# Software-pipelined schedule for the DLRM tower: the MLP layers of tile t-1 are interleaved with the transposes and Gram products of tile t, and the split of the last half tile is removed

A Trainium2 kernel in raw Bass, reviewed for correctness before it was run.

## The reference

~~~python
import numpy as np
import jax
import jax.numpy as jnp
def _softmax(x, axis=-1):
    return jax.nn.softmax(x, axis=axis)
def _gelu(x):
    return jax.nn.gelu(x, approximate=True)
def _silu(x):
    return jax.nn.silu(x)
def _sigmoid(x):
    return jax.nn.sigmoid(x)
def _layernorm(x, axis=-1, eps=1e-05):
    m = jnp.mean(x, axis=axis, keepdims=True)
    v = jnp.var(x, axis=axis, keepdims=True)
    return (x - m) / jnp.sqrt(v + eps)
def _scatter_add(tgt, idx, src, axis=0):
    return tgt.at[idx].add(src)
def _segment_sum(src, seg, n):
    return jax.ops.segment_sum(src, seg, n)
kernel_name = 'mk_dlrm_tower_d1_rec_r8_4da8f4'
def setup_inputs(seed: int=0):
    np.random.seed(seed)
    _w = jnp.asarray
    def _rec_inputs():
        import jax
        import jax.numpy as jnp
        _tk = jax.random.key(seed)
        ids = jnp.stack([jax.random.randint(jax.random.fold_in(_tk, 200 + f), (512,), 0, v, jnp.int32) for f, v in enumerate([12500, 1250, 12500, 1000, 1250, 1250, 1000, 1250, 12500, 12500, 1250, 12500, 125000, 1250, 1250, 1000, 1250, 1250, 1000, 1000, 12500, 1250, 1250, 12500, 12500, 1000])], axis=1)
        tbl_0 = 0.05 * jax.random.normal(jax.random.fold_in(_tk, 500 + 0), (12500, 128), jnp.float32)
        tbl_1 = 0.05 * jax.random.normal(jax.random.fold_in(_tk, 500 + 1), (1250, 128), jnp.float32)
        tbl_2 = 0.05 * jax.random.normal(jax.random.fold_in(_tk, 500 + 2), (12500, 128), jnp.float32)
        tbl_3 = 0.05 * jax.random.normal(jax.random.fold_in(_tk, 500 + 3), (1000, 128), jnp.float32)
        tbl_4 = 0.05 * jax.random.normal(jax.random.fold_in(_tk, 500 + 4), (1250, 128), jnp.float32)
        tbl_5 = 0.05 * jax.random.normal(jax.random.fold_in(_tk, 500 + 5), (1250, 128), jnp.float32)
        tbl_6 = 0.05 * jax.random.normal(jax.random.fold_in(_tk, 500 + 6), (1000, 128), jnp.float32)
        tbl_7 = 0.05 * jax.random.normal(jax.random.fold_in(_tk, 500 + 7), (1250, 128), jnp.float32)
        tbl_8 = 0.05 * jax.random.normal(jax.random.fold_in(_tk, 500 + 8), (12500, 128), jnp.float32)
        tbl_9 = 0.05 * jax.random.normal(jax.random.fold_in(_tk, 500 + 9), (12500, 128), jnp.float32)
        tbl_10 = 0.05 * jax.random.normal(jax.random.fold_in(_tk, 500 + 10), (1250, 128), jnp.float32)
        tbl_11 = 0.05 * jax.random.normal(jax.random.fold_in(_tk, 500 + 11), (12500, 128), jnp.float32)
        tbl_12 = 0.05 * jax.random.normal(jax.random.fold_in(_tk, 500 + 12), (125000, 128), jnp.float32)
        tbl_13 = 0.05 * jax.random.normal(jax.random.fold_in(_tk, 500 + 13), (1250, 128), jnp.float32)
        tbl_14 = 0.05 * jax.random.normal(jax.random.fold_in(_tk, 500 + 14), (1250, 128), jnp.float32)
        tbl_15 = 0.05 * jax.random.normal(jax.random.fold_in(_tk, 500 + 15), (1000, 128), jnp.float32)
        tbl_16 = 0.05 * jax.random.normal(jax.random.fold_in(_tk, 500 + 16), (1250, 128), jnp.float32)
        tbl_17 = 0.05 * jax.random.normal(jax.random.fold_in(_tk, 500 + 17), (1250, 128), jnp.float32)
        tbl_18 = 0.05 * jax.random.normal(jax.random.fold_in(_tk, 500 + 18), (1000, 128), jnp.float32)
        tbl_19 = 0.05 * jax.random.normal(jax.random.fold_in(_tk, 500 + 19), (1000, 128), jnp.float32)
        tbl_20 = 0.05 * jax.random.normal(jax.random.fold_in(_tk, 500 + 20), (12500, 128), jnp.float32)
        tbl_21 = 0.05 * jax.random.normal(jax.random.fold_in(_tk, 500 + 21), (1250, 128), jnp.float32)
        tbl_22 = 0.05 * jax.random.normal(jax.random.fold_in(_tk, 500 + 22), (1250, 128), jnp.float32)
        tbl_23 = 0.05 * jax.random.normal(jax.random.fold_in(_tk, 500 + 23), (12500, 128), jnp.float32)
        tbl_24 = 0.05 * jax.random.normal(jax.random.fold_in(_tk, 500 + 24), (12500, 128), jnp.float32)
        tbl_25 = 0.05 * jax.random.normal(jax.random.fold_in(_tk, 500 + 25), (1000, 128), jnp.float32)
        _rk = jax.random.fold_in(_tk, 7)
        r_dense_features = -0.000520686 + 1.00062 * jax.random.normal(jax.random.fold_in(_rk, 101), (512, 128), jnp.float32)
        W_top1 = 0.0405887 * jax.random.normal(jax.random.fold_in(_tk, 801), (607, 512), jnp.float32)
        W_top2 = 0.0441942 * jax.random.normal(jax.random.fold_in(_tk, 802), (512, 256), jnp.float32)
        W_top3 = 0.0625 * jax.random.normal(jax.random.fold_in(_tk, 803), (256, 1), jnp.float32)
        b_top1 = jnp.zeros((512,), jnp.float32)
        b_top2 = jnp.zeros((256,), jnp.float32)
        return (r_dense_features, ids, tbl_0, tbl_1, tbl_2, tbl_3, tbl_4, tbl_5, tbl_6, tbl_7, tbl_8, tbl_9, tbl_10, tbl_11, tbl_12, tbl_13, tbl_14, tbl_15, tbl_16, tbl_17, tbl_18, tbl_19, tbl_20, tbl_21, tbl_22, tbl_23, tbl_24, tbl_25, W_top1, b_top1, W_top2, b_top2, W_top3)
    r_dense_features, ids, tbl_0, tbl_1, tbl_2, tbl_3, tbl_4, tbl_5, tbl_6, tbl_7, tbl_8, tbl_9, tbl_10, tbl_11, tbl_12, tbl_13, tbl_14, tbl_15, tbl_16, tbl_17, tbl_18, tbl_19, tbl_20, tbl_21, tbl_22, tbl_23, tbl_24, tbl_25, W_top1, b_top1, W_top2, b_top2, W_top3 = _rec_inputs()
    def _L0_rec_setup():
        import jax, jax.numpy as jnp
        import numpy as np
        NUM_SPARSE = 26
        EMBED_DIM = 128
        BATCH = 2048
        key = jax.random.key(seed)
        k1, k2 = jax.random.split(key)
        dense_features = jax.random.normal(k1, (BATCH, EMBED_DIM), dtype=jnp.float32)
        sparse_features = jax.random.normal(k2, (BATCH, NUM_SPARSE, EMBED_DIM), dtype=jnp.float32)
        return {'dense_features': dense_features, 'sparse_features': sparse_features}
    _L0_rec_all = _L0_rec_setup()
    _L0_rec_in = {k: v for k, v in _L0_rec_all.items() if k in ()}
    del _L0_rec_all
    return {'r_dense_features': r_dense_features, 'ids': ids, 'tbl_0': tbl_0, 'tbl_1': tbl_1, 'tbl_2': tbl_2, 'tbl_3': tbl_3, 'tbl_4': tbl_4, 'tbl_5': tbl_5, 'tbl_6': tbl_6, 'tbl_7': tbl_7, 'tbl_8': tbl_8, 'tbl_9': tbl_9, 'tbl_10': tbl_10, 'tbl_11': tbl_11, 'tbl_12': tbl_12, 'tbl_13': tbl_13, 'tbl_14': tbl_14, 'tbl_15': tbl_15, 'tbl_16': tbl_16, 'tbl_17': tbl_17, 'tbl_18': tbl_18, 'tbl_19': tbl_19, 'tbl_20': tbl_20, 'tbl_21': tbl_21, 'tbl_22': tbl_22, 'tbl_23': tbl_23, 'tbl_24': tbl_24, 'tbl_25': tbl_25, 'W_top1': W_top1, 'b_top1': b_top1, 'W_top2': W_top2, 'b_top2': b_top2, 'W_top3': W_top3}
def reference(r_dense_features, ids, tbl_0, tbl_1, tbl_2, tbl_3, tbl_4, tbl_5, tbl_6, tbl_7, tbl_8, tbl_9, tbl_10, tbl_11, tbl_12, tbl_13, tbl_14, tbl_15, tbl_16, tbl_17, tbl_18, tbl_19, tbl_20, tbl_21, tbl_22, tbl_23, tbl_24, tbl_25, W_top1, b_top1, W_top2, b_top2, W_top3):
    import jax
    import jax.numpy as jnp
    def _L0_rec_ref(dense_features, sparse_features):
        import jax, jax.numpy as jnp
        import numpy as np
        NUM_SPARSE = 26
        EMBED_DIM = 128
        BATCH = 2048
        F = NUM_SPARSE + 1
        combined = jnp.concatenate([dense_features[:, None, :], sparse_features], axis=1)
        interactions = jnp.einsum('bfd,bgd->bfg', combined, combined)
        iu, ju = jnp.triu_indices(F, k=1)
        interactions_flat = interactions[:, iu, ju]
        return jnp.concatenate([dense_features, interactions_flat], axis=1)
    e = jnp.stack([tbl_0[ids[:, 0]], tbl_1[ids[:, 1]], tbl_2[ids[:, 2]], tbl_3[ids[:, 3]], tbl_4[ids[:, 4]], tbl_5[ids[:, 5]], tbl_6[ids[:, 6]], tbl_7[ids[:, 7]], tbl_8[ids[:, 8]], tbl_9[ids[:, 9]], tbl_10[ids[:, 10]], tbl_11[ids[:, 11]], tbl_12[ids[:, 12]], tbl_13[ids[:, 13]], tbl_14[ids[:, 14]], tbl_15[ids[:, 15]], tbl_16[ids[:, 16]], tbl_17[ids[:, 17]], tbl_18[ids[:, 18]], tbl_19[ids[:, 19]], tbl_20[ids[:, 20]], tbl_21[ids[:, 21]], tbl_22[ids[:, 22]], tbl_23[ids[:, 23]], tbl_24[ids[:, 24]], tbl_25[ids[:, 25]]], axis=1)
    z = _L0_rec_ref(r_dense_features, e)
    z = z.reshape(z.shape[0], -1)
    h = jnp.concatenate([z, r_dense_features], axis=1)
    h = jnp.maximum(h @ W_top1 + b_top1, 0.0)
    h = jnp.maximum(h @ W_top2 + b_top2, 0.0)
    y = h @ W_top3
    return y
_drawn_inputs = setup_inputs
def setup_inputs(seed=0):
    import zlib
    import numpy as np
    out = dict(_drawn_inputs(seed))
    spreads = {'b_top1': (0.0, 0.1), 'b_top2': (0.0, 0.1)}
    factors = {}
    for name, (base, spread) in spreads.items():
        noise = np.random.default_rng([zlib.crc32(name.encode()), seed]).standard_normal(out[name].shape)
        drawn = base * np.exp(spread * noise) if base else spread * noise
        out[name] = jnp.asarray(drawn.astype(out[name].dtype))
    for name, factor in factors.items():
        out[name] = (out[name] * factor).astype(out[name].dtype)
    return out
~~~

## The kernel before

This version passed the check below.

~~~python
import concourse.bass as bass
from concourse import mybir
from contextlib import ExitStack
F32 = mybir.dt.float32
BF16 = mybir.dt.bfloat16
I32 = mybir.dt.int32
U32 = mybir.dt.uint32
ALU = mybir.AluOpType
ACT = mybir.ActivationFunctionType
P = 128
BATCH = 512
EMBED = 128
TABLE_ROWS = [12500, 1250, 12500, 1000, 1250, 1250, 1000, 1250, 12500, 12500, 1250, 12500, 125000,
              1250, 1250, 1000, 1250, 1250, 1000, 1000, 12500, 1250, 1250, 12500, 12500, 1000]
SPARSE = len(TABLE_ROWS)
FEATURES = SPARSE + 1
HIDDEN1 = 512
HIDDEN2 = 256
TILE = 128
TILES = BATCH // TILE
HALF = TILE // 2
HOT = 4
HOT_ROWS = min(TABLE_ROWS)
HOT_TABLES = [f for f in range(SPARSE) if TABLE_ROWS[f] == HOT_ROWS][:HOT]
COLD_TABLES = [f for f in range(SPARSE) if f not in HOT_TABLES]
HOT_BLOCKS = -(-HOT_ROWS // P)
HOT_PARTS = HOT_ROWS // HOT_BLOCKS
assert HOT_BLOCKS * HOT_PARTS == HOT_ROWS and len(HOT_TABLES) == HOT
SPLITS = 3
KEPT = 1 + HOT
GATHERS = len(COLD_TABLES) * HALF // P
PER_GATHER = P // HALF
SLOTS = 32
QUAD = 4
UNITS = 2
UNIT = HALF // UNITS
QUADS = UNIT // QUAD
COLS = FEATURES - 1
PAIR_TILES = -(-COLS // QUAD)
N1 = HIDDEN1 // P
N2 = HIDDEN2 // P
BANK = 512
GROUPS = [range(g, min(g + BANK // P, GATHERS)) for g in range(0, GATHERS, BANK // P)]
def pieces_of_last_half():
    ends = [HOT + PER_GATHER * (group[-1] + 1) for group in GROUPS]
    return [([0], 0, ends[0]), (list(range(1, len(GROUPS))), ends[0], COLS)]
def dlrm_tower(nc, table, ids, table_base, hot_tables, hot_ids, hot_row, dense_t, identity, w_pairs,
               w_dense_a, w_dense_b, b_top1, w_top2, b_top2, w_top3, out):
    with ExitStack() as ctx:
        def sbuf(name, shape, dtype=F32):
            return ctx.enter_context(nc.sbuf_tensor(name, shape, dtype))
        def psum(name, columns):
            return ctx.enter_context(nc.psum_tensor(name, [P, columns], F32))
        def sem(name):
            return ctx.enter_context(nc.semaphore(name))
        ids_sb = sbuf("ids_sb", [P, TILES * 2, GATHERS], I32)
        base_sb = sbuf("base_sb", [P, GATHERS], I32)
        rows = sbuf("rows", [P, TILES * 2, GATHERS], I32)
        hot_ids_sb = sbuf("hot_ids_sb", [HOT_PARTS, TILES, HOT, TILE], I32)
        hot_row_sb = sbuf("hot_row_sb", [HOT_PARTS, HOT_BLOCKS], I32)
        hot_rest = sbuf("hot_rest", [HOT_PARTS, HOT, HOT_BLOCKS, EMBED])
        hot_split = [sbuf(f"hot_split{i}", [HOT_PARTS, HOT, HOT_BLOCKS, EMBED], BF16) for i in range(SPLITS)]
        one_hot = sbuf("one_hot", [HOT_PARTS, HOT, HOT_BLOCKS, TILE], BF16)
        kept = sbuf("kept", [P, KEPT, BATCH])
        gathered = [sbuf(f"gathered{h}", [P, GATHERS, EMBED]) for h in range(2)]
        features_t = [sbuf(f"features_t{h}", [P, HALF, SLOTS]) for h in range(2)]
        ident_sb = sbuf("ident_sb", [P, P])
        pairs = sbuf("pairs", [P, PAIR_TILES, TILE])
        w_pairs_sb = sbuf("w_pairs_sb", [P, PAIR_TILES, HIDDEN1])
        w_dense_in = sbuf("w_dense_in", [P, 2, HIDDEN1])
        w_dense = sbuf("w_dense", [P, HIDDEN1])
        w2_sb = sbuf("w2_sb", [P, N1, HIDDEN2])
        w3_sb = sbuf("w3_sb", [P, N2])
        b1_sb = sbuf("b1_sb", [P, N1])
        b2_sb = sbuf("b2_sb", [P, N2])
        h1 = sbuf("h1", [P, N1, TILE])
        h2 = sbuf("h2", [P, N2, TILE])
        y_row = sbuf("y_row", [1, BATCH])
        ps_turn = [psum(f"ps_turn{k}", BANK) for k in range(2)]
        ps_gram = [psum(f"ps_gram{u}", QUADS * P) for u in range(UNITS)]
        ps_mlp = [psum(f"ps_mlp{k}", BANK) for k in range(2)]
        ids_loaded = sem("ids_loaded")
        hot_row_loaded = sem("hot_row_loaded")
        hot_ids_loaded = [sem(f"hot_ids_loaded{i}") for i in range(2)]
        hot_loaded = [sem(f"hot_loaded{k}") for k in range(HOT)]
        dense_loaded = sem("dense_loaded")
        ident_loaded = sem("ident_loaded")
        w_dense_loaded = sem("w_dense_loaded")
        w1_loaded = sem("w1_loaded")
        w2_loaded = sem("w2_loaded")
        bias_loaded = sem("bias_loaded")
        slots_zeroed = sem("slots_zeroed")
        w_dense_ready = sem("w_dense_ready")
        rows_ready = sem("rows_ready")
        high_ready = sem("high_ready")
        rest_ready = sem("rest_ready")
        middle_ready = sem("middle_ready")
        low_ready = sem("low_ready")
        one_hot_ready = sem("one_hot_ready")
        hot_read = sem("hot_read")
        hot_kept = sem("hot_kept")
        arrived = [[sem(f"arrived{h}_{g}") for g in range(len(GROUPS))] for h in range(2)]
        turned = [sem(f"turned{h}") for h in range(2)]
        kept_placed = sem("kept_placed")
        placed_dve = sem("placed_dve")
        placed_act = sem("placed_act")
        gram_done = [sem(f"gram_done{u}") for u in range(UNITS)]
        pairs_dve = [sem(f"pairs_dve{u}") for u in range(UNITS)]
        pairs_act = [sem(f"pairs_act{u}") for u in range(UNITS)]
        h1_sum = [sem(f"h1_sum{k}") for k in range(2)]
        h1_ready = [sem(f"h1_ready{k}") for k in range(2)]
        h2_sum = [sem(f"h2_sum{k}") for k in range(2)]
        h2_ready = [sem(f"h2_ready{k}") for k in range(2)]
        y_sum = sem("y_sum")
        y_ready = sem("y_ready")
        stored = sem("stored")
        block = ctx.enter_context(nc.Block())
        last_tile = TILES - 1
        def number(h, g):
            return h * len(GROUPS) + g
        def is_last(t):
            return isinstance(t, int) and t == last_tile
        def reused(engine, semaphore, uses):
            if not (isinstance(uses, int) and uses == 0):
                engine.wait_ge(semaphore, uses)
        def place_group(copy, h, g):
            first, n = PER_GATHER * GROUPS[g][0], PER_GATHER * len(GROUPS[g])
            return copy(features_t[h][:, :, KEPT + first:KEPT + first + n],
                        ps_turn[number(h, g) % 2][:, 0:n * HALF].rearrange("p (f s) -> p s f", s=HALF))
        def place_pairs(copy, h, u, samples, lo=0, hi=COLS):
            for j in samples:
                for j2 in range(QUAD):
                    n, q = len(range(lo + j2, hi, QUAD)), lo // QUAD
                    at = h * HALF + u * UNIT + j
                    dst = pairs[32 * j2:32 * j2 + 32, q:q + n, at:at + UNIT - QUAD + 1:QUAD]
                    src = ps_gram[u][32 * j:32 * j + 32, :].rearrange("p (i c) -> p i c", c=P)
                    c = j * COLS + lo + j2
                    last = copy(dst.rearrange("p q i -> p i q"), src[:, :, c:c + QUAD * (n - 1) + 1:QUAD])
            return last
        @block.sync
        def _(sp):
            sp.dma_start(ids_sb[:, :], ids).then_inc(ids_loaded, 16)
            sp.dma_start(base_sb[:, :], table_base).then_inc(ids_loaded, 16)
            sp.dma_start(hot_row_sb[:, :], hot_row).then_inc(hot_row_loaded, 16)
            for k in range(HOT):
                sp.dma_start(hot_rest[:, k], hot_tables[k]).then_inc(hot_loaded[k], 16)
            sp.dma_start(w_dense_in[:, 0, :], w_dense_a).then_inc(w_dense_loaded, 16)
            sp.dma_start(w_dense_in[:, 1, :], w_dense_b).then_inc(w_dense_loaded, 16)
            sp.dma_start(w_pairs_sb[:, :, :], w_pairs).then_inc(w1_loaded, 16)
            sp.dma_start(w2_sb[:, :, :], w_top2).then_inc(w2_loaded, 16)
            sp.dma_start(w3_sb[:, :], w_top3).then_inc(w2_loaded, 16)
            sp.wait_ge(y_ready, TILES)
            sp.dma_start(out, y_row[:, :]).then_inc(stored, 16)
            sp.wait_ge(stored, 16)
        @block.gpsimd
        def _(pool):
            pool.wait_ge(rows_ready, 1)
            for t in range(TILES):
                for h in range(2):
                    for g, group in enumerate(GROUPS):
                        if t >= 1:
                            pool.wait_ge(turned[h], (t - 1) * len(GROUPS) + g + 1)
                        for k in group:
                            pool.indirect_dma_start(
                                out=gathered[h][:, k, :], out_offset=None, in_=table,
                                in_offset=bass.IndirectOffsetOnAxis(
                                    ap=rows[:, 2 * t + h, k:k + 1].bitcast(U32), axis=0),
                            ).then_inc(arrived[h][g], 16)
        @block.tensor
        def _(pe):
            def read_hot(t):
                pe.wait_ge(one_hot_ready, (t + 1) * HOT)
                for k in range(HOT):
                    if isinstance(t, int) and t == 0:
                        pe.wait_ge(low_ready, k + 1)
                    for i in range(SPLITS):
                        for b in range(HOT_BLOCKS):
                            last = nc.tensor.matmul(
                                ps_mlp[1][:, k * TILE:(k + 1) * TILE], hot_split[i][:, k, b, :],
                                one_hot[:, k, b, :], start=(i == 0 and b == 0),
                                stop=(i == SPLITS - 1 and b == HOT_BLOCKS - 1))
                last.then_inc(hot_read, 1)
            def turn(t, h, g):
                group, n = GROUPS[g], number(h, g)
                pe.wait_ge(arrived[h][g], (t + 1) * (16 * len(group)))
                reused(pe, (placed_dve, placed_act)[n % 2], t * len(GROUPS) + n // 2)
                for i, k in enumerate(group):
                    last = nc.tensor.transpose(ps_turn[n % 2][:, i * P:(i + 1) * P],
                                               gathered[h][:, k, :], ident_sb[:, :])
                last.then_inc(turned[h], 1)
            def gram(t, h, done, last_group, lo=0, hi=COLS):
                n = number(h, last_group) + 1
                pe.wait_ge(placed_dve, t * len(GROUPS) + (n + 1) // 2)
                pe.wait_ge(placed_act, t * len(GROUPS) + n // 2)
                pe.wait_ge(kept_placed, t * 2 + h + 1)
                for u in range(UNITS):
                    reused(pe, pairs_dve[u], done)
                    reused(pe, pairs_act[u], done)
                    for i in range(QUADS):
                        s = u * UNIT + i * QUAD
                        dst = ps_gram[u][:, i * P:i * P + QUAD * COLS].rearrange("p (s c) -> p s c", c=COLS)
                        last = nc.tensor.matmul(
                            dst[:, :, lo:hi], features_t[h][:, s:s + QUAD, :].rearrange("p s f -> p (s f)"),
                            features_t[h][:, s:s + QUAD, 1 + lo:1 + hi], start=True, stop=True)
                    last.then_inc(gram_done[u], 1)
            def first_layer(t, at, width, tiles, done, first, last_part):
                if first:
                    pe.wait_ge(w_dense_ready, 1)
                    pe.wait_ge(w1_loaded, 16)
                    pe.wait_ge(dense_loaded, 16)
                    reused(pe, y_ready, t)
                pe.wait_ge(pairs_dve[UNITS - 1], done)
                pe.wait_ge(pairs_act[UNITS - 1], done)
                for n in range(N1):
                    if n == N1 // 2 and first and not is_last(t):
                        pe.wait_ge(hot_kept, t + 2)
                    dst = ps_mlp[n // 2][:, (n % 2) * TILE + at:(n % 2) * TILE + at + width]
                    cols = slice(n * P, (n + 1) * P)
                    if 0 in tiles:
                        nc.tensor.matmul(dst, w_dense[:, cols], kept[:, 0, bass.ds(t * TILE + at, width)],
                                         start=(first and n % 2 == 0), stop=False, skip_group_check=True)
                    for q in tiles:
                        last = nc.tensor.matmul(dst, w_pairs_sb[:, q, cols], pairs[:, q, at:at + width],
                                                start=False, stop=(q == PAIR_TILES - 1), skip_group_check=True)
                    if n % 2 == 1 and last_part:
                        last.then_inc(h1_sum[n // 2], 1)
            def upper_layers(t):
                pe.wait_ge(h1_ready[0], t + 1)
                pe.wait_ge(w2_loaded, 32)
                pe.wait_ge(h1_ready[1], t + 1)
                for n in range(N2):
                    for k in range(N1):
                        last = nc.tensor.matmul(ps_mlp[n][:, 0:TILE], w2_sb[:, k, n * P:(n + 1) * P], h1[:, k, :],
                                                start=(k == 0), stop=(k == N1 - 1))
                    last.then_inc(h2_sum[n], 1)
                pe.wait_ge(h2_ready[0], t + 1)
                pe.wait_ge(h2_ready[1], t + 1)
                for k in range(N2):
                    last = nc.tensor.matmul(ps_mlp[0][0:1, 0:TILE], w3_sb[:, k:k + 1], h2[:, k, :],
                                            start=(k == 0), stop=(k == N2 - 1))
                last.then_inc(y_sum, 1)
            def tile(t):
                for h in range(2):
                    for g in range(len(GROUPS)):
                        turn(t, h, g)
                    gram(t, h, t * 2 + h, len(GROUPS) - 1)
                read_hot(t + 1)
                first_layer(t, 0, TILE, range(PAIR_TILES), t * 2 + 2, True, True)
                upper_layers(t)
            read_hot(0)
            pe.wait_ge(ident_loaded, 16)
            pe.wait_ge(slots_zeroed, 3)
            tile(0)
            with pe.Fori(1, last_tile) as t:
                tile(t)
            t, done = last_tile, 2 * last_tile
            for g in range(len(GROUPS)):
                turn(t, 0, g)
            gram(t, 0, done, len(GROUPS) - 1)
            first_layer(t, 0, HALF, range(PAIR_TILES), done + 1, True, False)
            for i, (groups, lo, hi) in enumerate(pieces_of_last_half()):
                for g in groups:
                    turn(t, 1, g)
                gram(t, 1, done + 1 + i, groups[-1], lo, hi)
                first_layer(t, HALF, HALF, range(lo // QUAD, -(-hi // QUAD)), done + 2 + i, False, hi == COLS)
            upper_layers(t)
        @block.vector
        def _(dve):
            def make_one_hot(t):
                for k in range(HOT):
                    wanted = hot_ids_sb[:, bass.ds(t, 1), k, :].to_broadcast([HOT_PARTS, HOT_BLOCKS, TILE])
                    held = hot_row_sb[:, :].unsqueeze(2).to_broadcast([HOT_PARTS, HOT_BLOCKS, TILE])
                    nc.vector.tensor_tensor(one_hot[:, k], wanted, held, ALU.is_equal).then_inc(one_hot_ready, 1)
            def take_away(k, part):
                return nc.vector.tensor_tensor(hot_rest[:, k], hot_rest[:, k], hot_split[part][:, k], ALU.subtract)
            def place_my_groups(t, h, groups):
                for g in groups:
                    if number(h, g) % 2 == 0:
                        dve.wait_ge(turned[h], t * len(GROUPS) + g + 1)
                        place_group(nc.vector.tensor_copy, h, g).then_inc(placed_dve, 1)
            def place_kept(t, h):
                dve.wait_ge(turned[h], t * len(GROUPS) + 1)
                dve.wait_ge(hot_kept, t + 1)
                nc.vector.tensor_copy(features_t[h][:, :, 0:KEPT],
                                      kept[:, :, bass.ds(t * TILE + h * HALF, HALF)].rearrange("p f s -> p s f")
                                      ).then_inc(kept_placed, 1)
            def place_my_pairs(h, done, lo=0, hi=COLS):
                for u in range(UNITS):
                    dve.wait_ge(gram_done[u], done)
                    place_pairs(nc.vector.tensor_copy, h, u, range(QUAD // 2), lo, hi).then_inc(pairs_dve[u], 1)
            def finish(t):
                dve.wait_ge(h1_sum[0], t + 1)
                for n in range(N1 // 2):
                    last = nc.vector.tensor_scalar(h1[:, n, :], ps_mlp[0][:, n * TILE:(n + 1) * TILE],
                                                   b1_sb[:, n:n + 1], 0.0, ALU.add, ALU.max)
                last.then_inc(h1_ready[0], 1)
                dve.wait_ge(h2_sum[0], t + 1)
                nc.vector.tensor_scalar(h2[:, 0, :], ps_mlp[0][:, 0:TILE], b2_sb[:, 0:1], 0.0,
                                        ALU.add, ALU.max).then_inc(h2_ready[0], 1)
                dve.wait_ge(y_sum, t + 1)
                nc.vector.tensor_copy(y_row[:, bass.ds(t * TILE, TILE)], ps_mlp[0][0:1, 0:TILE]).then_inc(y_ready, 1)
            def tile(t):
                for h in range(2):
                    place_kept(t, h)
                    place_my_groups(t, h, range(len(GROUPS)))
                    if h == 0:
                        dve.wait_ge(hot_read, t + 1)
                        make_one_hot(t + 1)
                    place_my_pairs(h, t * 2 + h + 1)
                finish(t)
            dve.wait_ge(ids_loaded, 32)
            nc.vector.tensor_tensor(rows[:, :, :], ids_sb[:, :, :],
                                    base_sb[:, :].unsqueeze(1).to_broadcast([P, TILES * 2, GATHERS]),
                                    ALU.add).then_inc(rows_ready, 1)
            dve.wait_ge(hot_row_loaded, 16)
            dve.wait_ge(hot_ids_loaded[0], 16)
            make_one_hot(0)
            for step in range(HOT + 1):
                if step < HOT:
                    dve.wait_ge(high_ready, step + 1)
                    take_away(step, 0).then_inc(rest_ready, 1)
                if step >= 1:
                    dve.wait_ge(middle_ready, step)
                    nc.vector.tensor_tensor(hot_split[2][:, step - 1], hot_rest[:, step - 1],
                                            hot_split[1][:, step - 1], ALU.subtract).then_inc(low_ready, 1)
            for h in range(2):
                nc.vector.memset(features_t[h][:, :, FEATURES:SLOTS], 0.0).then_inc(slots_zeroed, 1)
            nc.vector.memset(pairs[P // 2:P, PAIR_TILES - 1, :], 0.0).then_inc(slots_zeroed, 1)
            dve.wait_ge(dense_loaded, 16)
            dve.wait_ge(bias_loaded, 32)
            dve.wait_ge(hot_ids_loaded[1], 16)
            dve.wait_ge(w_dense_loaded, 32)
            nc.vector.tensor_tensor(w_dense[:, :], w_dense_in[:, 0, :], w_dense_in[:, 1, :],
                                    ALU.add).then_inc(w_dense_ready, 1)
            tile(0)
            with dve.Fori(1, last_tile) as t:
                tile(t)
            t = last_tile
            place_kept(t, 0)
            place_my_groups(t, 0, range(len(GROUPS)))
            place_my_pairs(0, t * 2 + 1)
            place_kept(t, 1)
            for i, (groups, lo, hi) in enumerate(pieces_of_last_half()):
                if i >= 1:
                    dve.wait_ge(gram_done[UNITS - 1], t * 2 + 1 + i)
                place_my_groups(t, 1, groups)
                place_my_pairs(1, t * 2 + 2 + i, lo, hi)
            finish(t)
        @block.scalar
        def _(act):
            def keep_hot(t):
                act.wait_ge(hot_read, t + 1)
                nc.scalar.copy(kept[:, 1:KEPT, bass.ds(t * TILE, TILE)],
                               ps_mlp[1][:, :].rearrange("p (f s) -> p f s", s=TILE)).then_inc(hot_kept, 1)
            def place_my_groups(t, h, groups):
                for g in groups:
                    if number(h, g) % 2 == 1:
                        act.wait_ge(turned[h], t * len(GROUPS) + g + 1)
                        place_group(nc.scalar.copy, h, g).then_inc(placed_act, 1)
            def place_my_pairs(h, done, lo=0, hi=COLS):
                for u in range(UNITS):
                    act.wait_ge(gram_done[u], done)
                    place_pairs(nc.scalar.copy, h, u, range(QUAD // 2, QUAD), lo, hi).then_inc(pairs_act[u], 1)
            def finish(t):
                act.wait_ge(h1_sum[1], t + 1)
                for n in range(N1 // 2, N1):
                    last = nc.scalar.activation(h1[:, n, :], ps_mlp[1][:, (n % 2) * TILE:(n % 2 + 1) * TILE],
                                                ACT.Relu, bias=b1_sb[:, n:n + 1])
                last.then_inc(h1_ready[1], 1)
                act.wait_ge(h2_sum[1], t + 1)
                nc.scalar.activation(h2[:, 1, :], ps_mlp[1][:, 0:TILE], ACT.Relu,
                                     bias=b2_sb[:, 1:2]).then_inc(h2_ready[1], 1)
            def tile(t):
                for h in range(2):
                    place_my_groups(t, h, range(len(GROUPS)))
                    place_my_pairs(h, t * 2 + h + 1)
                keep_hot(t + 1)
                finish(t)
            act.dma_start(hot_ids_sb[:, 0], hot_ids[:, 0]).then_inc(hot_ids_loaded[0], 16)
            act.dma_start(ident_sb[:, :], identity).then_inc(ident_loaded, 16)
            act.dma_start(kept[:, 0, :], dense_t).then_inc(dense_loaded, 16)
            act.dma_start(hot_ids_sb[:, 1:TILES], hot_ids[:, 1:TILES]).then_inc(hot_ids_loaded[1], 16)
            act.dma_start(b1_sb[:, :], b_top1).then_inc(bias_loaded, 16)
            act.dma_start(b2_sb[:, :], b_top2).then_inc(bias_loaded, 16)
            for step in range(HOT + 1):
                if step < HOT:
                    act.wait_ge(hot_loaded[step], 16)
                    nc.scalar.copy(hot_split[0][:, step], hot_rest[:, step]).then_inc(high_ready, 1)
                if step >= 1:
                    act.wait_ge(rest_ready, step)
                    nc.scalar.copy(hot_split[1][:, step - 1], hot_rest[:, step - 1]).then_inc(middle_ready, 1)
            keep_hot(0)
            act.wait_ge(bias_loaded, 32)
            tile(0)
            with act.Fori(1, last_tile) as t:
                tile(t)
            t = last_tile
            place_my_groups(t, 0, range(len(GROUPS)))
            place_my_pairs(0, t * 2 + 1)
            for i, (groups, lo, hi) in enumerate(pieces_of_last_half()):
                if i >= 1:
                    act.wait_ge(gram_done[UNITS - 1], t * 2 + 1 + i)
                place_my_groups(t, 1, groups)
                place_my_pairs(1, t * 2 + 2 + i, lo, hi)
            finish(t)
def kernel(**inputs):
    import numpy as np
    import concourse.bacc as bacc
    from concourse.bass_utils import run_bass_kernel_spmd
    tables = [np.asarray(inputs[f"tbl_{f}"]) for f in range(SPARSE)]
    ids = np.asarray(inputs["ids"])
    w1 = np.asarray(inputs["W_top1"])
    assert [len(table) for table in tables] == TABLE_ROWS
    sizes = [TABLE_ROWS[f] for f in COLD_TABLES]
    first = np.array([sum(sizes[:k]) for k in range(len(sizes))], np.int32)
    ids_laid = ids[:, COLD_TABLES].reshape(TILES * 2, HALF, GATHERS, PER_GATHER).transpose(3, 1, 0, 2)
    base = np.repeat(first.reshape(GATHERS, PER_GATHER).T, HALF, axis=0)
    hot_ids = ids[:, HOT_TABLES].reshape(TILES, TILE, HOT).transpose(0, 2, 1)
    slot = {0: 0} | {1 + f: 1 + i for i, f in enumerate(HOT_TABLES + COLD_TABLES)}
    w_pairs = np.zeros((QUAD, 32, PAIR_TILES, HIDDEN1), w1.dtype)
    at = EMBED
    for i in range(FEATURES):
        for j in range(i + 1, FEATURES):
            f, g = sorted((slot[i], slot[j]))
            w_pairs[(g - 1) % QUAD, f, (g - 1) // QUAD] = w1[at]
            at += 1
    arrays = {
        "table": np.concatenate([tables[f] for f in COLD_TABLES], axis=0),
        "ids": ids_laid.reshape(P, TILES * 2, GATHERS),
        "table_base": base,
        "hot_tables": np.stack([tables[f].reshape(HOT_PARTS, HOT_BLOCKS, EMBED) for f in HOT_TABLES]),
        "hot_ids": np.broadcast_to(hot_ids, (HOT_PARTS, TILES, HOT, TILE)),
        "hot_row": np.arange(HOT_ROWS, dtype=np.int32).reshape(HOT_PARTS, HOT_BLOCKS),
        "dense_t": np.asarray(inputs["r_dense_features"]).T,
        "identity": np.eye(P, dtype=np.float32),
        "w_pairs": w_pairs.reshape(P, PAIR_TILES, HIDDEN1),
        "w_dense_a": w1[0:EMBED],
        "w_dense_b": w1[at:at + EMBED],
        "b_top1": np.asarray(inputs["b_top1"]).reshape(N1, P).T,
        "w_top2": np.asarray(inputs["W_top2"]).reshape(N1, P, HIDDEN2).transpose(1, 0, 2),
        "b_top2": np.asarray(inputs["b_top2"]).reshape(N2, P).T,
        "w_top3": np.asarray(inputs["W_top3"]).reshape(N2, P).T,
    }
    arrays = {name: np.ascontiguousarray(a) for name, a in arrays.items()}
    nc = bacc.Bacc("TRN2", target_bir_lowering=False, num_devices=1)
    args = {name: nc.dram_tensor(name, a.shape, mybir.dt.from_np(a.dtype), kind="ExternalInput").ap()
            for name, a in arrays.items()}
    out = nc.dram_tensor("out", (1, BATCH), F32, kind="ExternalOutput").ap()
    dlrm_tower(nc, out=out, **args)
    r = run_bass_kernel_spmd(nc, [arrays], core_ids=[0])
    return r.results[0]["out"].reshape(BATCH, 1)
~~~

## The change

The change overlaps the three MLP layers of one batch tile with the feature work of the next, so that TensorE does not wait while VectorE and ScalarE apply bias and ReLU. The first tile becomes a prologue without MLP work, the loop and the last tile run `first_layer(t - 1, ...)`, `second_layer(t - 1)` and `third_layer(t - 1)` between transposes, and the last tile's MLP follows as an epilogue. The hot-table product for the next tile is cut into two halves around the last transpose group. The special column split of the last half tile goes away, so every tile uses the same Gram and pair-placement code.

~~~diff
--- before.py
+++ after.py
@@ -40,11 +40,8 @@
 N1 = HIDDEN1 // P
 N2 = HIDDEN2 // P
 BANK = 512
 GROUPS = [range(g, min(g + BANK // P, GATHERS)) for g in range(0, GATHERS, BANK // P)]
-def pieces_of_last_half():
-    ends = [HOT + PER_GATHER * (group[-1] + 1) for group in GROUPS]
-    return [([0], 0, ends[0]), (list(range(1, len(GROUPS))), ends[0], COLS)]
 def dlrm_tower(nc, table, ids, table_base, hot_tables, hot_ids, hot_row, dense_t, identity, w_pairs,
                w_dense_a, w_dense_b, b_top1, w_top2, b_top2, w_top3, out):
     with ExitStack() as ctx:
         def sbuf(name, shape, dtype=F32):
@@ -126,16 +123,16 @@
         def place_group(copy, h, g):
             first, n = PER_GATHER * GROUPS[g][0], PER_GATHER * len(GROUPS[g])
             return copy(features_t[h][:, :, KEPT + first:KEPT + first + n],
                         ps_turn[number(h, g) % 2][:, 0:n * HALF].rearrange("p (f s) -> p s f", s=HALF))
-        def place_pairs(copy, h, u, samples, lo=0, hi=COLS):
+        def place_pairs(copy, h, u, samples):
             for j in samples:
                 for j2 in range(QUAD):
-                    n, q = len(range(lo + j2, hi, QUAD)), lo // QUAD
+                    n = len(range(j2, COLS, QUAD))
                     at = h * HALF + u * UNIT + j
-                    dst = pairs[32 * j2:32 * j2 + 32, q:q + n, at:at + UNIT - QUAD + 1:QUAD]
+                    dst = pairs[32 * j2:32 * j2 + 32, 0:n, at:at + UNIT - QUAD + 1:QUAD]
                     src = ps_gram[u][32 * j:32 * j + 32, :].rearrange("p (i c) -> p i c", c=P)
-                    c = j * COLS + lo + j2
+                    c = j * COLS + j2
                     last = copy(dst.rearrange("p q i -> p i q"), src[:, :, c:c + QUAD * (n - 1) + 1:QUAD])
             return last
         @block.sync
         def _(sp):
@@ -167,104 +164,117 @@
                                     ap=rows[:, 2 * t + h, k:k + 1].bitcast(U32), axis=0),
                             ).then_inc(arrived[h][g], 16)
         @block.tensor
         def _(pe):
-            def read_hot(t):
-                pe.wait_ge(one_hot_ready, (t + 1) * HOT)
-                for k in range(HOT):
+            def read_hot(t, tables):
+                for k in tables:
+                    if k == 0:
+                        pe.wait_ge(one_hot_ready, (t + 1) * HOT)
                     if isinstance(t, int) and t == 0:
                         pe.wait_ge(low_ready, k + 1)
                     for i in range(SPLITS):
                         for b in range(HOT_BLOCKS):
                             last = nc.tensor.matmul(
                                 ps_mlp[1][:, k * TILE:(k + 1) * TILE], hot_split[i][:, k, b, :],
                                 one_hot[:, k, b, :], start=(i == 0 and b == 0),
                                 stop=(i == SPLITS - 1 and b == HOT_BLOCKS - 1))
-                last.then_inc(hot_read, 1)
+                    if k == HOT - 1:
+                        last.then_inc(hot_read, 1)
             def turn(t, h, g):
                 group, n = GROUPS[g], number(h, g)
                 pe.wait_ge(arrived[h][g], (t + 1) * (16 * len(group)))
                 reused(pe, (placed_dve, placed_act)[n % 2], t * len(GROUPS) + n // 2)
                 for i, k in enumerate(group):
                     last = nc.tensor.transpose(ps_turn[n % 2][:, i * P:(i + 1) * P],
                                                gathered[h][:, k, :], ident_sb[:, :])
                 last.then_inc(turned[h], 1)
-            def gram(t, h, done, last_group, lo=0, hi=COLS):
-                n = number(h, last_group) + 1
+            def gram(t, h):
+                n = (h + 1) * len(GROUPS)
                 pe.wait_ge(placed_dve, t * len(GROUPS) + (n + 1) // 2)
                 pe.wait_ge(placed_act, t * len(GROUPS) + n // 2)
                 pe.wait_ge(kept_placed, t * 2 + h + 1)
                 for u in range(UNITS):
-                    reused(pe, pairs_dve[u], done)
-                    reused(pe, pairs_act[u], done)
+                    reused(pe, pairs_dve[u], t * 2 + h)
+                    reused(pe, pairs_act[u], t * 2 + h)
                     for i in range(QUADS):
                         s = u * UNIT + i * QUAD
-                        dst = ps_gram[u][:, i * P:i * P + QUAD * COLS].rearrange("p (s c) -> p s c", c=COLS)
                         last = nc.tensor.matmul(
-                            dst[:, :, lo:hi], features_t[h][:, s:s + QUAD, :].rearrange("p s f -> p (s f)"),
-                            features_t[h][:, s:s + QUAD, 1 + lo:1 + hi], start=True, stop=True)
+                            ps_gram[u][:, i * P:i * P + QUAD * COLS],
+                            features_t[h][:, s:s + QUAD, :].rearrange("p s f -> p (s f)"),
+                            features_t[h][:, s:s + QUAD, 1:FEATURES], start=True, stop=True)
                     last.then_inc(gram_done[u], 1)
-            def first_layer(t, at, width, tiles, done, first, last_part):
-                if first:
-                    pe.wait_ge(w_dense_ready, 1)
-                    pe.wait_ge(w1_loaded, 16)
-                    pe.wait_ge(dense_loaded, 16)
+            def first_layer(t, k):
+                if k == 0:
+                    pe.wait_ge(pairs_dve[UNITS - 1], t * 2 + 2)
+                    pe.wait_ge(pairs_act[UNITS - 1], t * 2 + 2)
                     reused(pe, y_ready, t)
-                pe.wait_ge(pairs_dve[UNITS - 1], done)
-                pe.wait_ge(pairs_act[UNITS - 1], done)
-                for n in range(N1):
-                    if n == N1 // 2 and first and not is_last(t):
-                        pe.wait_ge(hot_kept, t + 2)
-                    dst = ps_mlp[n // 2][:, (n % 2) * TILE + at:(n % 2) * TILE + at + width]
+                else:
+                    pe.wait_ge(hot_kept, t + 2 if not is_last(t) else t + 1)
+                for n in range(k * N1 // 2, (k + 1) * N1 // 2):
+                    dst = ps_mlp[k][:, (n % 2) * TILE:(n % 2 + 1) * TILE]
                     cols = slice(n * P, (n + 1) * P)
-                    if 0 in tiles:
-                        nc.tensor.matmul(dst, w_dense[:, cols], kept[:, 0, bass.ds(t * TILE + at, width)],
-                                         start=(first and n % 2 == 0), stop=False, skip_group_check=True)
-                    for q in tiles:
-                        last = nc.tensor.matmul(dst, w_pairs_sb[:, q, cols], pairs[:, q, at:at + width],
-                                                start=False, stop=(q == PAIR_TILES - 1), skip_group_check=True)
-                    if n % 2 == 1 and last_part:
-                        last.then_inc(h1_sum[n // 2], 1)
-            def upper_layers(t):
+                    nc.tensor.matmul(dst, w_dense[:, cols], kept[:, 0, bass.ds(t * TILE, TILE)],
+                                     start=True, stop=False)
+                    for q in range(PAIR_TILES):
+                        last = nc.tensor.matmul(dst, w_pairs_sb[:, q, cols], pairs[:, q, :],
+                                                start=False, stop=(q == PAIR_TILES - 1))
+                last.then_inc(h1_sum[k], 1)
+            def second_layer(t):
                 pe.wait_ge(h1_ready[0], t + 1)
-                pe.wait_ge(w2_loaded, 32)
                 pe.wait_ge(h1_ready[1], t + 1)
                 for n in range(N2):
                     for k in range(N1):
                         last = nc.tensor.matmul(ps_mlp[n][:, 0:TILE], w2_sb[:, k, n * P:(n + 1) * P], h1[:, k, :],
                                                 start=(k == 0), stop=(k == N1 - 1))
                     last.then_inc(h2_sum[n], 1)
+            def third_layer(t):
                 pe.wait_ge(h2_ready[0], t + 1)
                 pe.wait_ge(h2_ready[1], t + 1)
                 for k in range(N2):
                     last = nc.tensor.matmul(ps_mlp[0][0:1, 0:TILE], w3_sb[:, k:k + 1], h2[:, k, :],
                                             start=(k == 0), stop=(k == N2 - 1))
                 last.then_inc(y_sum, 1)
             def tile(t):
-                for h in range(2):
-                    for g in range(len(GROUPS)):
-                        turn(t, h, g)
-                    gram(t, h, t * 2 + h, len(GROUPS) - 1)
-                read_hot(t + 1)
-                first_layer(t, 0, TILE, range(PAIR_TILES), t * 2 + 2, True, True)
-                upper_layers(t)
-            read_hot(0)
+                turn(t, 0, 0)
+                turn(t, 0, 1)
+                first_layer(t - 1, 0)
+                turn(t, 0, 2)
+                first_layer(t - 1, 1)
+                gram(t, 0)
+                turn(t, 1, 0)
+                second_layer(t - 1)
+                turn(t, 1, 1)
+                third_layer(t - 1)
+                if not is_last(t):
+                    read_hot(t + 1, range(HOT // 2))
+                turn(t, 1, 2)
+                if not is_last(t):
+                    read_hot(t + 1, range(HOT // 2, HOT))
+                gram(t, 1)
             pe.wait_ge(ident_loaded, 16)
+            turn(0, 0, 0)
+            read_hot(0, range(HOT))
+            turn(0, 0, 1)
             pe.wait_ge(slots_zeroed, 3)
-            tile(0)
+            turn(0, 0, 2)
+            gram(0, 0)
+            turn(0, 1, 0)
+            turn(0, 1, 1)
+            read_hot(1, range(HOT // 2))
+            turn(0, 1, 2)
+            read_hot(1, range(HOT // 2, HOT))
+            gram(0, 1)
+            pe.wait_ge(w_dense_ready, 1)
+            pe.wait_ge(w1_loaded, 16)
+            pe.wait_ge(w2_loaded, 32)
+            pe.wait_ge(dense_loaded, 16)
             with pe.Fori(1, last_tile) as t:
                 tile(t)
-            t, done = last_tile, 2 * last_tile
-            for g in range(len(GROUPS)):
-                turn(t, 0, g)
-            gram(t, 0, done, len(GROUPS) - 1)
-            first_layer(t, 0, HALF, range(PAIR_TILES), done + 1, True, False)
-            for i, (groups, lo, hi) in enumerate(pieces_of_last_half()):
-                for g in groups:
-                    turn(t, 1, g)
-                gram(t, 1, done + 1 + i, groups[-1], lo, hi)
-                first_layer(t, HALF, HALF, range(lo // QUAD, -(-hi // QUAD)), done + 2 + i, False, hi == COLS)
-            upper_layers(t)
+            tile(last_tile)
+            first_layer(last_tile, 0)
+            first_layer(last_tile, 1)
+            second_layer(last_tile)
+            third_layer(last_tile)
         @block.vector
         def _(dve):
             def make_one_hot(t):
                 for k in range(HOT):
@@ -283,32 +293,41 @@
                 dve.wait_ge(hot_kept, t + 1)
                 nc.vector.tensor_copy(features_t[h][:, :, 0:KEPT],
                                       kept[:, :, bass.ds(t * TILE + h * HALF, HALF)].rearrange("p f s -> p s f")
                                       ).then_inc(kept_placed, 1)
-            def place_my_pairs(h, done, lo=0, hi=COLS):
+            def place_my_pairs(t, h):
                 for u in range(UNITS):
-                    dve.wait_ge(gram_done[u], done)
-                    place_pairs(nc.vector.tensor_copy, h, u, range(QUAD // 2), lo, hi).then_inc(pairs_dve[u], 1)
-            def finish(t):
+                    dve.wait_ge(gram_done[u], t * 2 + h + 1)
+                    place_pairs(nc.vector.tensor_copy, h, u, range(QUAD // 2)).then_inc(pairs_dve[u], 1)
+            def first_units(t):
                 dve.wait_ge(h1_sum[0], t + 1)
                 for n in range(N1 // 2):
                     last = nc.vector.tensor_scalar(h1[:, n, :], ps_mlp[0][:, n * TILE:(n + 1) * TILE],
                                                    b1_sb[:, n:n + 1], 0.0, ALU.add, ALU.max)
                 last.then_inc(h1_ready[0], 1)
+            def second_units(t):
                 dve.wait_ge(h2_sum[0], t + 1)
                 nc.vector.tensor_scalar(h2[:, 0, :], ps_mlp[0][:, 0:TILE], b2_sb[:, 0:1], 0.0,
                                         ALU.add, ALU.max).then_inc(h2_ready[0], 1)
+            def score(t):
                 dve.wait_ge(y_sum, t + 1)
                 nc.vector.tensor_copy(y_row[:, bass.ds(t * TILE, TILE)], ps_mlp[0][0:1, 0:TILE]).then_inc(y_ready, 1)
+            def hot_rows(t):
+                dve.wait_ge(hot_read, t)
+                make_one_hot(t)
             def tile(t):
-                for h in range(2):
-                    place_kept(t, h)
-                    place_my_groups(t, h, range(len(GROUPS)))
-                    if h == 0:
-                        dve.wait_ge(hot_read, t + 1)
-                        make_one_hot(t + 1)
-                    place_my_pairs(h, t * 2 + h + 1)
-                finish(t)
+                place_kept(t, 0)
+                place_my_groups(t, 0, [0])
+                first_units(t - 1)
+                place_my_groups(t, 0, [2])
+                if not is_last(t):
+                    hot_rows(t + 1)
+                place_my_pairs(t, 0)
+                place_kept(t, 1)
+                second_units(t - 1)
+                place_my_groups(t, 1, [1])
+                score(t - 1)
+                place_my_pairs(t, 1)
             dve.wait_ge(ids_loaded, 32)
             nc.vector.tensor_tensor(rows[:, :, :], ids_sb[:, :, :],
                                     base_sb[:, :].unsqueeze(1).to_broadcast([P, TILES * 2, GATHERS]),
                                     ALU.add).then_inc(rows_ready, 1)
@@ -331,22 +350,22 @@
             dve.wait_ge(hot_ids_loaded[1], 16)
             dve.wait_ge(w_dense_loaded, 32)
             nc.vector.tensor_tensor(w_dense[:, :], w_dense_in[:, 0, :], w_dense_in[:, 1, :],
                                     ALU.add).then_inc(w_dense_ready, 1)
-            tile(0)
+            place_my_groups(0, 0, [0])
+            place_kept(0, 0)
+            place_my_groups(0, 0, [2])
+            hot_rows(1)
+            place_my_pairs(0, 0)
+            place_kept(0, 1)
+            place_my_groups(0, 1, [1])
+            place_my_pairs(0, 1)
             with dve.Fori(1, last_tile) as t:
                 tile(t)
-            t = last_tile
-            place_kept(t, 0)
-            place_my_groups(t, 0, range(len(GROUPS)))
-            place_my_pairs(0, t * 2 + 1)
-            place_kept(t, 1)
-            for i, (groups, lo, hi) in enumerate(pieces_of_last_half()):
-                if i >= 1:
-                    dve.wait_ge(gram_done[UNITS - 1], t * 2 + 1 + i)
-                place_my_groups(t, 1, groups)
-                place_my_pairs(1, t * 2 + 2 + i, lo, hi)
-            finish(t)
+            tile(last_tile)
+            first_units(last_tile)
+            second_units(last_tile)
+            score(last_tile)
         @block.scalar
         def _(act):
             def keep_hot(t):
                 act.wait_ge(hot_read, t + 1)
@@ -356,27 +375,32 @@
                 for g in groups:
                     if number(h, g) % 2 == 1:
                         act.wait_ge(turned[h], t * len(GROUPS) + g + 1)
                         place_group(nc.scalar.copy, h, g).then_inc(placed_act, 1)
-            def place_my_pairs(h, done, lo=0, hi=COLS):
+            def place_my_pairs(t, h):
                 for u in range(UNITS):
-                    act.wait_ge(gram_done[u], done)
-                    place_pairs(nc.scalar.copy, h, u, range(QUAD // 2, QUAD), lo, hi).then_inc(pairs_act[u], 1)
-            def finish(t):
+                    act.wait_ge(gram_done[u], t * 2 + h + 1)
+                    place_pairs(nc.scalar.copy, h, u, range(QUAD // 2, QUAD)).then_inc(pairs_act[u], 1)
+            def first_units(t):
                 act.wait_ge(h1_sum[1], t + 1)
                 for n in range(N1 // 2, N1):
                     last = nc.scalar.activation(h1[:, n, :], ps_mlp[1][:, (n % 2) * TILE:(n % 2 + 1) * TILE],
                                                 ACT.Relu, bias=b1_sb[:, n:n + 1])
                 last.then_inc(h1_ready[1], 1)
+            def second_units(t):
                 act.wait_ge(h2_sum[1], t + 1)
                 nc.scalar.activation(h2[:, 1, :], ps_mlp[1][:, 0:TILE], ACT.Relu,
                                      bias=b2_sb[:, 1:2]).then_inc(h2_ready[1], 1)
             def tile(t):
-                for h in range(2):
-                    place_my_groups(t, h, range(len(GROUPS)))
-                    place_my_pairs(h, t * 2 + h + 1)
-                keep_hot(t + 1)
-                finish(t)
+                place_my_groups(t, 0, [1])
+                first_units(t - 1)
+                place_my_pairs(t, 0)
+                place_my_groups(t, 1, [0])
+                second_units(t - 1)
+                place_my_groups(t, 1, [2])
+                if not is_last(t):
+                    keep_hot(t + 1)
+                place_my_pairs(t, 1)
             act.dma_start(hot_ids_sb[:, 0], hot_ids[:, 0]).then_inc(hot_ids_loaded[0], 16)
             act.dma_start(ident_sb[:, :], identity).then_inc(ident_loaded, 16)
             act.dma_start(kept[:, 0, :], dense_t).then_inc(dense_loaded, 16)
             act.dma_start(hot_ids_sb[:, 1:TILES], hot_ids[:, 1:TILES]).then_inc(hot_ids_loaded[1], 16)
@@ -390,20 +414,18 @@
                     act.wait_ge(rest_ready, step)
                     nc.scalar.copy(hot_split[1][:, step - 1], hot_rest[:, step - 1]).then_inc(middle_ready, 1)
             keep_hot(0)
             act.wait_ge(bias_loaded, 32)
-            tile(0)
+            place_my_groups(0, 0, [1])
+            place_my_pairs(0, 0)
+            place_my_groups(0, 1, [0, 2])
+            keep_hot(1)
+            place_my_pairs(0, 1)
             with act.Fori(1, last_tile) as t:
                 tile(t)
-            t = last_tile
-            place_my_groups(t, 0, range(len(GROUPS)))
-            place_my_pairs(0, t * 2 + 1)
-            for i, (groups, lo, hi) in enumerate(pieces_of_last_half()):
-                if i >= 1:
-                    act.wait_ge(gram_done[UNITS - 1], t * 2 + 1 + i)
-                place_my_groups(t, 1, groups)
-                place_my_pairs(1, t * 2 + 2 + i, lo, hi)
-            finish(t)
+            tile(last_tile)
+            first_units(last_tile)
+            second_units(last_tile)
 def kernel(**inputs):
     import numpy as np
     import concourse.bacc as bacc
     from concourse.bass_utils import run_bass_kernel_spmd
~~~

## The check

The check is the build for the chip, then a run in the instruction-level simulator with its race detector on. The run must end, and the outputs must be finite and agree with the reference within bounds. The ways it can end:

A. it passes
B. a data race: two accesses to the same memory (SBUF, PSUM or DRAM) that nothing orders, a PSUM bank conflict among them
C. a semaphore race: a wait that different increments can meet, or an increment or clear that is not ordered with a wait and can change what the wait sees
D. deadlock or hang: instructions wait on each other for ever, whether the build finds the cycle, the simulator stops, or the run times out
E. NaN or inf turns up in an output or on the way
F. wrong values: finite, but they differ from the reference by more than the check allows
G. a read of memory that was never written or still holds another tile's data, or an access out of bounds
H. the build refuses the kernel: no space, an operand or instruction that the hardware rules do not allow, or a check of the builder such as low-precision accumulation
I. the chip stops the program with an error

## The review, before the run

Constants: 11 gathers in 3 groups, 4 tiles, and the loop runs t = 1, 2. PSUM use is 2 banks of `ps_turn`, 4 of `ps_gram` and 2 of `ps_mlp`, which makes 8.

**`ps_mlp[1]`** carries three uses: hot rows, first layer n = 2, 3, and second layer n = 1.
- `first_layer(t-1, 1)` overwrites the output of `read_hot(t)`. It waits for `hot_kept` at (t-1)+2 = t+1, the value `keep_hot(t)` gives. In the epilogue, `first_layer(3, 1)` waits for 4, the final count.
- `second_layer` waits for `h1_ready[1]`.
- `read_hot(t+1)` follows `third_layer(t-1)`, which waits for `h2_ready[1]`, so ScalarE has finished reading.
- The prologue's `read_hot(1)` has no direct wait on `keep_hot(0)`. The order comes through `place_kept(0,0)`, which waits for `hot_kept` 1, and `gram(0,0)`, which waits for `kept_placed` 1. Closed.

**`ps_mlp[0]`**: `first_layer(t-1, 0)` waits for `y_ready` at t-1, which is `score(t-2)`. On the first trip this is a wait for 0, which is correct because nothing came before. The later layers are gated by `h1_ready[0]` and `h2_ready[0]`.

**`pairs`** has one copy and is now read one tile late.
- `first_layer(t-1, 0)` waits for `pairs_dve[1]` and `pairs_act[1]` at 2t, the total through tile t-1.
- Tile t overwrites `pairs` only after `gram_done[u]` reaches 2t+1. `gram(t,0)` stands after both first-layer halves in PE order. The Trainium skill's TensorE page says matmuls start and complete in program order, so the reads are finished.

**`h1`, `h2`**: `first_units(t)` needs `h1_sum` from `first_layer(t)`, which PE issues after `second_layer(t-1)`. `h2` follows the same pattern with `h2_sum` and `third_layer(t-1)`.

**`features_t`, `ps_turn`**: each placer makes 3 placements per tile. The bank waits 3t + n//2 and the Gram waits (3t+2 and 3t+1 for h = 0, 3t+3 for both at h = 1) match. `place_kept(t,h)` waits for `turned[h]` at 3t+1, after `gram(t-1,h)`.

**`one_hot`**: `hot_rows(t+1)` waits for `hot_read` t+1, that is, all of `read_hot(t)`. The increment is only at `k == HOT - 1`. The second half needs no further `one_hot_ready` wait, because the first half waited for all four.

**`kept`**: `place_kept(0,1)` may overlap `keep_hot(1)`, but the columns are 64:128 against 128:256. Interleaved disjoint writes already ran concurrently on `features_t`.

**Deadlock.** A walk of the prologue, one steady trip and the tail finds no cycle. The tightest chain is `third_layer(t-1)` waiting for `second_units(t-1)` on both engines. Those sit behind `place_my_pairs(t,0)` and `turn(t,1,0)`, and the PE work that both depend on is issued earlier. `turn(t,1,2)` needs `placed_act` 3t+2, from ScalarE's group [0] placed before. In the last tile all three engines skip hot work together.

**Accumulation.** `first_layer` now uses `start=True` for each n in one bank. The groups run one after another, and the Trainium skill's PSUM page says the start flag clears bits, not data, so n = 0 survives. `read_hot` already relied on this.

**Uninitialised reads.** `slots_zeroed` 3 still comes before the first `gram`. The unwritten `ps_gram` columns 104 to 127 of each block are never read (largest index 78+25 = 103). PE's weight waits precede the loop, where the first MLP use is.

**PSUM collisions in `ps_gram`**: VectorE reads partitions 0-63 and ScalarE 64-127, which are different quadrants.

**Least trusted**: two builder matters. The Gram output is now a 2-D slice of 104 columns against a 3-D moving operand of 4×26; the counts agree. Loop expressions now contain `t - 1` inside waits and `bass.ds((t-1)*TILE, TILE)`; the values stay in 0..1, so bounds hold.

**Numerics**: same products in fp32, with no new precision loss.

A 88%, B 4%, C 1%, D 2%, E 0.5%, F 1.5%, G 1%, H 1.5%, I 0.5%.

Forecast: A

## The result

The version passed the check.

## Why

The version passed, so the account below rests on the code. No variant with a wait or a line removed is shown. Every "would have" below is not run.

**`pairs`, one copy, read one tile later.** This is the main new hazard. Placers write it for tile t after `gram_done[u]` reaches 2t+1. That increment comes from `gram(t, 0)`, which stands in `tile` after `first_layer(t - 1, 0)` and `first_layer(t - 1, 1)`. Matmuls complete in program order, so both reads have finished. Moving `gram(t, 0)` one line up, above `first_layer(t - 1, 1)`, would have let VectorE overwrite its share of columns 0:64 while that half still had to read them. ScalarE would still have been held, since its `first_units(t - 1)` waits for `h1_sum[1]` before `place_my_pairs(t, 0)`.

**`ps_mlp[1]`, three users.**
- `read_hot(t)` output is read by `keep_hot(t)`. `first_layer(t - 1, 1)` may overwrite it after `pe.wait_ge(hot_kept, t + 2 if not is_last(t) else t + 1)`. Called with t-1, the first arm gives t+1, which is the count after `keep_hot(t)`. The epilogue call with 3 takes the second arm and waits for 4, the total for tiles 0 to 3. Using `t + 2` there would wait for 5, which never comes.
- `read_hot(t + 1, ...)` stands after `third_layer(t - 1)`, which waits for both `h2_ready` semaphores, so ScalarE has read the second-layer result.
- In the prologue `read_hot(1, ...)` has no direct wait on `keep_hot(0)`. The order is transitive: `place_kept(0, 0)` waits for `hot_kept` 1 and raises `kept_placed`, and `gram(0, 0)` waits for `kept_placed` 1. A second path gives the same order: `hot_rows(1)` stands after `place_kept(0, 0)` on VectorE, and `read_hot(1, ...)` waits for the `one_hot_ready` count that it raises.

**`ps_mlp[0]`.** `reused(pe, y_ready, t)`, called with t-1, waits for `score(t - 2)`. On the first loop trip it waits for 0.

**`one_hot`.** `read_hot` is split over two calls, but `hot_read` rises only under `if k == HOT - 1:`. `hot_rows` waits for `hot_read`, so it cannot rewrite `one_hot` between the halves. An increment in each call would have met the wait of `keep_hot` after the first half, so that it could copy columns the second half had still to write. `hot_rows(t + 1)` would still have been held by the `turned` wait of `place_kept(t, 0)`, since `turn(t, 0, 0)` stands after the whole of `read_hot(t)` in PE order.

**Accumulation.** `first_layer` now uses `start=True` for each n and drops `skip_group_check=True`. The n = 0 and n = 1 groups share a bank, but each group closes with its `stop` before the next starts. The later start clears only written bits, not data. The same holds in `read_hot`, since each table's whole group lies inside one iteration of k.

**`kept`.** In steady trips `place_kept(t, 1)` precedes `second_units(t - 1)` on VectorE, and `third_layer(t - 1)` waits for that before `read_hot(t + 1, ...)`. In the prologue no such chain exists, so `place_kept(0, 1)` and `keep_hot(1)` may overlap. Their columns are 64:128 and 128:256, so they share no bytes.

**Deadlock.** In each trip the waits on VectorE and ScalarE are met by PE work that stands earlier than the PE wait depending on them; `place_kept` also waits for a `hot_kept` count, which ScalarE raised in the trip before. An example is `third_layer(t - 1)`. It needs `second_units(t - 1)`, which stands behind `place_my_pairs(t, 0)` on both engines, and `gram(t, 0)` is already issued. All three engines guard hot work with the same `if not is_last(t):`.

The pass does not settle whether the new order is faster, nor how much margin each wait has.

## On a chip

A simulator pass says nothing about the speed of the overlap, and a chip run is not shown. The Trainium skill's PSUM page says two engines in the same bank and 32-partition quadrant at once raise an error; by the code `ps_mlp` is handed over by semaphores, and in `ps_gram` VectorE takes partitions 0-63 and ScalarE 64-127. Whether real timing uncovers anything else rests on nothing shown.

## The review in hindsight

The forecast was right. The deciding step was to follow each reused buffer through the new PE order rather than only through its own waits. For `pairs` the review noted that "`gram(t,0)` stands after both first-layer halves in PE order". For the prologue it saw that `read_hot(1)` has "no direct wait on `keep_hot(0)`" and closed the gap through `kept_placed` and `gram(0,0)`.

Putting numbers into the shifted calls also mattered: `hot_kept` at t+1 for the call with t-1, and 4 in the epilogue.

One small gap is real. The review discussed `start=True` for each n, but did not mention that `skip_group_check=True` was dropped from `first_layer`, which brings the group check back. The code closes this, since each group ends with `stop=(q == PAIR_TILES - 1)` before the next one starts.

The review also noted that `place_kept(0,1)` may overlap `keep_hot(1)`, without saying that steady trips order the two through `third_layer(t - 1)`. The conclusion does not change, because the columns are disjoint.

## What to carry to other kernels

When a stage is moved to run one trip later beside the next trip's work, list every buffer with a single copy and find what holds back its next writer; for `pairs` on VectorE it was the place of `gram(t, 0)` in PE order, not a new wait. Put numbers into every wait whose argument became t-1, at the first trip, a middle one and the epilogue. Check the prologue apart from the loop, since an order that the loop states with a wait may exist there only through a chain of other semaphores. When a compute producer is split into two calls and the waits on it keep their counts, check that its completion increment comes only from the last.
